# A change to a kernel

A Trainium2 kernel in Tile for eight cores. Each change is traced through the code before it is run; then its result is given, and at the end why.

## The reference

~~~python
import numpy as np
import jax
import jax.numpy as jnp
def _softmax(x, axis=-1):
    return jax.nn.softmax(x, axis=axis)
def _gelu(x):
    return jax.nn.gelu(x, approximate=True)
def _silu(x):
    return jax.nn.silu(x)
def _sigmoid(x):
    return jax.nn.sigmoid(x)
def _layernorm(x, axis=-1, eps=1e-5):
    m = jnp.mean(x, axis=axis, keepdims=True)
    v = jnp.var(x, axis=axis, keepdims=True)
    return (x - m) / jnp.sqrt(v + eps)
def _scatter_add(tgt, idx, src, axis=0):
    return tgt.at[idx].add(src)
def _segment_sum(src, seg, n):
    return jax.ops.segment_sum(src, seg, n)
kernel_name = 'mk_rec_standalone_d1_rec_572006'
def setup_float32(seed: int = 0):
    np.random.seed(seed)
    _w = jnp.asarray
    def _rec_inputs():
        import jax
        import jax.numpy as jnp
        _rk = jax.random.key(0)
        r_x = -0.000520686 + 1.00062 * jax.random.normal(jax.random.fold_in(_rk, 1), (1024, 512), jnp.float32)
        return r_x
    r_x = _rec_inputs()
    def _L0_rec_setup():
        import jax, jax.numpy as jnp
        import numpy as np
        FEATURE_SIZE = 512
        MODEL_SIZE = 512
        EMBEDDING_SIZE = 64
        BATCH = 4096
        key = jax.random.key(0)
        k_x, k_w, k_lw, k_lb = jax.random.split(key, 4)
        x = jax.random.normal(k_x, (BATCH, FEATURE_SIZE), dtype=jnp.float32)
        weight = jax.random.uniform(k_w, (EMBEDDING_SIZE, FEATURE_SIZE, MODEL_SIZE), dtype=jnp.float32)
        bound = 1.0 / np.sqrt(FEATURE_SIZE)
        lin_w = jax.random.uniform(k_lw, (MODEL_SIZE, FEATURE_SIZE), dtype=jnp.float32, minval=-bound, maxval=bound)
        lin_b = jax.random.uniform(k_lb, (MODEL_SIZE,), dtype=jnp.float32, minval=-bound, maxval=bound)
        return {'x': x, 'weight': weight, 'lin_w': lin_w, 'lin_b': lin_b}
    _L0_rec_all = _L0_rec_setup()
    _L0_rec_in = {k: v for k, v in _L0_rec_all.items() if k in ('weight', 'lin_w', 'lin_b', )}
    del _L0_rec_all
    return {
        "r_x": r_x,
        "L0_rec_weight": _L0_rec_in["weight"],
        "L0_rec_lin_w": _L0_rec_in["lin_w"],
        "L0_rec_lin_b": _L0_rec_in["lin_b"],
    }
def reference_float32(r_x, L0_rec_weight, L0_rec_lin_w, L0_rec_lin_b):
    import jax
    import jax.numpy as jnp
    def _L0_rec_ref(x, weight, lin_w, lin_b):
        import jax, jax.numpy as jnp
        import numpy as np
        FEATURE_SIZE = 512
        MODEL_SIZE = 512
        EMBEDDING_SIZE = 64
        BATCH = 4096
        out_lin = x @ lin_w.T + lin_b
        xv = jnp.einsum('bf,efm->bem', x, weight)
        zp = jnp.einsum('bf,efm->bem', jnp.square(x), jnp.square(weight))
        interaction = 0.5 * jnp.sum(jnp.square(xv) - zp, axis=1)
        return out_lin + interaction
    y = _L0_rec_ref(r_x, L0_rec_weight, L0_rec_lin_w, L0_rec_lin_b)
    return y
def setup_inputs():
    return {k: jnp.asarray(v).astype(jnp.bfloat16) for k, v in setup_float32(0).items()}
def reference(**inputs):
    out = reference_float32(**{k: v.astype(jnp.float32) for k, v in inputs.items()})
    return jax.tree.map(lambda v: v.astype(jnp.bfloat16), out)
~~~

## The kernel

This version passes the check below.

~~~python
from concourse import mybir
from concourse.masks import make_identity
BF = mybir.dt.bfloat16
F32 = mybir.dt.float32
ALU = mybir.AluOpType
ACTF = mybir.ActivationFunctionType
ENG = mybir.EngineType
M = 64
E = 64
NB = 8
EC = 8
NC = E // EC
WP = ((4, 5), (6, 7), (2, 3))
POOL_W = (4, 5, 6, 7)
POOL_SQ = (4, 5, 6, 7)
ACT_W = (0, 1, 2, 3)
DVE_W = (0, 1, 2, 3)
def input_shard_spec():
    ax = ("core_a", "core_b", "hbm")
    return {
        "L0_rec_weight": (None, None, ax),
        "L0_rec_lin_w": (ax, None),
        "L0_rec_lin_b": (ax,),
    }
def kernel(tc, ins, outs):
    nc = tc.nc
    x, w, lw, lb = (ins[k] for k in ("r_x", "L0_rec_weight", "L0_rec_lin_w", "L0_rec_lin_b"))
    out = outs[0]
    with (
        tc.sbuf_pool(name="const", bufs=1) as cp,
        tc.sbuf_pool(name="work", bufs=4) as wp,
        tc.sbuf_pool(name="squares", bufs=16) as sp,
        tc.sbuf_pool(name="mid", bufs=8) as mp,
        tc.sbuf_pool(name="mid2", bufs=6) as mp2,
        tc.sbuf_pool(name="w2", bufs=2) as qp,
        tc.sbuf_pool(name="held", bufs=2) as hp,
        tc.psum_pool(name="ps", bufs=7) as pp,
        tc.psum_pool(name="ps1", bufs=1) as pp1,
    ):
        ident = cp.tile([128, 128], BF, name="ident")
        half = cp.tile([128, 128], BF, name="half")
        zt = cp.tile([128, 256], BF, name="zt")
        xb = [cp.tile([128, 512], BF, name=f"xb{t}") for t in range(NB)]
        wt = [cp.tile([128, EC, 4, M], BF, name=f"wt{k}") for k in range(NC)]
        tw = [[cp.tile([128, EC, 2, M], BF, name=f"tw{g}_{i}") for i in range(4)] for g in range(len(WP))]
        lwn = cp.tile([M, 512], BF, name="lwn")
        bias = cp.tile([128, M], BF, name="bias")
        xT = [cp.tile([128, 4, 128], BF, name=f"xT{t}") for t in range(NB)]
        x2T = [cp.tile([128, 4, 128], BF, name=f"x2T{t}") for t in range(NB)]
        sx = [[cp.tile([128, 2, 128], BF, name=f"sx{i}_{j}") for j in range(4)] for i in range(NB // 2)]
        lwT = cp.tile([128, 4, M], BF, name="lwT")
        s2 = cp.tile([128, 4, M], BF, name="s2")
        wacc = cp.tile([128, 4 * M], F32, name="wacc")
        waccp = cp.tile([128, 4 * M], F32, name="waccp")
        sq0 = [cp.tile([128, EC, M], BF, name=f"sq0_{t}") for t in range(NB)]
        qd = [cp.tile([128, EC, M], BF, name=f"qd{i}") for i in range(3)]
        accb = cp.tile([128, 4, M], BF, name="accb")
        r2 = cp.tile([128, NB, M], F32, name="r2")
        res = cp.tile([128, NB, M], BF, name="res")
        every = cp.tile([128, NB, 8, M], BF, name="every")
        lz = pp1.tile([128, NB, M], F32, name="lz")
        tiny = cp.tile([128, 1], F32, name="tiny")
        V = nc.vector
        xv = x.rearrange("(t p) f -> t p f", p=128)
        def load_w(k, a, b):
            nc.sync.dma_start(
                out=wt[k][:, a:b].rearrange("p e c m -> p e (c m)"),
                in_=w[k * EC + a:k * EC + b].rearrange("e (p c) m -> p e (c m)", c=4),
            )
        def load_x(t):
            nc.sync.dma_start(out=xb[t][:], in_=xv[t])
        V.memset(zt[:], 0.0)
        with tc.manual_schedule(engines={ENG.SP}):
            load_x(0)
            load_w(0, 0, 2)
            load_w(0, 2, 4)
            load_x(1)
            load_w(0, 4, 8)
            for t in range(2, NB):
                load_x(t)
            for k in range(1, NC):
                load_w(k, 0, EC)
        make_identity(nc, ident[:])
        nc.gpsimd.tensor_scalar_mul(half[:], ident[:], 0.5)
        clk = {"pe": 11800.0, "dve": 11800.0, "act": 11800.0}
        chains = []
        later = []
        room = [450.0]
        LAT = 200.0
        DEP = 127.0
        def push(ops, ready=None, gate=None, prio=5):
            chains.append([clk["pe"] if ready is None else ready, list(ops), gate, prio])
        def dve_now(cost, ready, fn):
            run_dve(ready)
            fn()
            clk["dve"] = max(clk["dve"], ready) + cost
            return clk["dve"]
        def act_now(cost, ready, fn):
            run_act(ready)
            fn()
            clk["act"] = max(clk["act"], ready) + cost
            return clk["act"]
        def run_dve(until):
            while chains:
                ok = [ch for ch in chains if ch[2] is None or ch[2]()]
                if not ok:
                    return
                hit = [ch for ch in ok if ch[0] <= clk["dve"]]
                ch = min(hit, key=lambda c: c[3]) if hit else min(ok, key=lambda c: c[0])
                start = max(clk["dve"], ch[0])
                if start >= until:
                    return
                cost, fn = ch[1].pop(0)
                fn()
                clk["dve"] = start + cost
                ch[0] = clk["dve"] + DEP
                if not ch[1]:
                    chains.remove(ch)
        def run_act(until):
            while True:
                it = min(later, key=lambda c: c[0]) if later else None
                start = max(clk["act"], it[0]) if it else until
                if start < until:
                    later.remove(it)
                    clk["act"] = start + it[1]
                    it[2](clk["act"])
                elif not (until - clk["act"] > room[0] and until < 1e8 and act_extra()):
                    return
        def tick(dt):
            clk["pe"] += dt
            run_act(clk["pe"])
            run_dve(clk["pe"])
        def drain():
            while later or chains:
                n = len(later) + sum(len(c[1]) for c in chains)
                run_act(1e9)
                run_dve(1e9)
                assert n > len(later) + sum(len(c[1]) for c in chains)
        def transpose_x(t):
            ps = pp.tile([128, 512], F32, name="mm")
            pt = ps[:].bitcast(BF)[:, 0:512].rearrange("p (c b) -> p c b", c=4)
            for c in range(4):
                nc.tensor.transpose(pt[:, c], xb[t][:].rearrange("b (p c) -> b c p", c=4)[:, c, :], ident[:])
            if t == 0:
                V.tensor_copy(xT[t][:, 0:2], pt[:, 0:2])
                nc.scalar.copy(xT[t][:, 2:4], pt[:, 2:4])
            else:
                V.tensor_copy(xT[t][:], pt)
        pend = {t: [] for t in range(NB)}
        seen = set()
        def mms(t, k, dst, a=0, b=EC):
            for c in range(4):
                nc.tensor.matmul(dst, xT[t][:, c, :], wt[k][:, a:b, c, :], start=c == 0, stop=c == 3)
        done = [0] * NB
        quad = {}
        run = []
        ran = []
        def quad_ap(t):
            return qd[t % 3][:]
        def add_square(t, ap, ready):
            p = pend[t]
            p.append(ap)
            if t == NB - 2 and t in seen:
                prev = run[-1] if run else quad_ap(t)
                def more(prev=prev):
                    V.tensor_add(nxt[:], prev, ap)
                nxt = mp.tile([128, EC, M], BF, name="s")
                run.append(nxt[:])
                n = len(run)
                push(
                    [(335, lambda: (more(), ran.append(n)))], ready + LAT,
                    lambda: done[t] == 1 and len(ran) == n - 1, 1,
                )
                return
            if len(p) < 4:
                return
            s = [None, None, None]
            def pair(i):
                def f():
                    s[i] = mp.tile([128, EC, M], BF, name="s")
                    V.tensor_add(s[i][:], p[2 * i], p[2 * i + 1])
                return f
            def both():
                if t in quad:
                    s[2] = mp.tile([128, EC, M], BF, name="s")
                else:
                    quad[t] = s[2] = qd[t % 3]
                V.tensor_add(s[2][:], s[0][:], s[1][:])
                done[t] += 1
            pend[t] = []
            ops = [(335, pair(0)), (335, pair(1)), (335, both)]
            if t in seen:
                push(ops + final_ops(t, s), ready + LAT)
            elif t == NB - 1:
                push(ops + [(202, lambda: V.tensor_add(accb[:], s[2][:, 0:4], s[2][:, 4:8]))], ready + LAT)
            else:
                push(ops, ready + LAT)
            seen.add(t)
        def square(t, src, ready, cost=478):
            sq = sp.tile([128, EC, M], BF, name="sq")
            end = act_now(cost, ready, lambda: nc.scalar.activation(sq[:], src, ACTF.Square))
            add_square(t, sq[:], end)
        def std(t, k):
            ps = pp.tile([128, EC, M], F32, name="mm")
            mms(t, k, ps[:])
            square(t, ps[:], clk["pe"] + 1052 + LAT)
        def sums_x(i, eng):
            a1, a2 = xT[2 * i], xT[2 * i + 1]
            S1, S2, S3, S4 = sx[i]
            return [
                (202, lambda: eng.tensor_add(S1[:], a2[:, 0:2], a2[:, 2:4])),
                (202, lambda: eng.tensor_sub(S3[:], a1[:, 0:2], a2[:, 0:2])),
                (202, lambda: eng.tensor_sub(S2[:], S1[:], a1[:, 0:2])),
                (202, lambda: eng.tensor_sub(S4[:], a1[:, 2:4], S2[:])),
            ]
        def sums_w(g):
            ka, kb = WP[g]
            T1, T2, T3, T4 = tw[g]
            b1, b2 = wt[ka], wt[kb]
            return [
                (602, lambda: V.tensor_sub(T1[:], b2[:, :, 0:2], b1[:, :, 0:2])),
                (602, lambda: V.tensor_sub(T3[:], b2[:, :, 2:4], b2[:, :, 0:2])),
                (602, lambda: V.tensor_sub(T2[:], b2[:, :, 2:4], T1[:])),
                (602, lambda: V.tensor_sub(T4[:], b1[:, :, 2:4], T2[:])),
            ]
        def block(i, on_step, single=False):
            t1, t2 = 2 * i, 2 * i + 1
            S1, S2, S3, S4 = sx[i]
            st = [{} for _ in WP]
            def bank(g, nm):
                st[g][nm] = pp.tile([128, EC, M], F32, name="mm")
            def prod(g, nm, lhs, lc, rhs, rc, first):
                ps = st[g][nm]
                for c in range(2):
                    nc.tensor.matmul(
                        ps[:], lhs[:, lc + c, :], rhs[:, :, rc + c, :], start=first and c == 0, stop=c == 1,
                        skip_group_check=True,
                    )
            def snap(g, bk, nm):
                st[g][nm] = mp2.tile([128, EC, M], F32, name="snap")
                st[g][nm + "t"] = act_now(
                    478, clk["pe"] + 526 + LAT, lambda: nc.scalar.copy(st[g][nm][:], st[g][bk][:])
                )
            def combine(g, bk, nm, t):
                c = mp2.tile([128, EC, M], BF, name="cm")
                end = dve_now(
                    602, max(st[g][nm + "t"], clk["pe"]) + LAT,
                    lambda: V.tensor_add(c[:], st[g][bk][:], st[g][nm][:]),
                )
                def sq_of(e):
                    sq = sp.tile([128, EC, M], BF, name="sq")
                    nc.scalar.activation(sq[:], c[:], ACTF.Square)
                    add_square(t, sq[:], e)
                later.append([end + LAT, 520, sq_of])
            late = []
            def step():
                tick(526)
                for f in late:
                    f()
                late.clear()
                on_step()
            if single:
                g, (ka, kb) = 2, WP[2]
                for b in "ABC":
                    bank(g, b)
                prod(g, "A", xT[t1], 0, wt[ka], 0, True)
                snap(g, "A", "a")
                step()
                std(t1, 1)
                tick(1052)
                prod(g, "A", S2, 0, tw[g][1], 0, False)
                snap(g, "A", "b")
                step()
                prod(g, "B", S3, 0, tw[g][2], 0, True)
                step()
                prod(g, "C", xT[t1], 2, wt[ka], 2, True)
                late.append(lambda: combine(g, "C", "a", t1))
                step()
                prod(g, "A", S1, 0, tw[g][0], 0, False)
                snap(g, "A", "u")
                step()
                std(t2, 1)
                tick(1052)
                combine(g, "B", "u", t2)
                prod(g, "A", S4, 0, wt[kb], 2, False)
                square(t1, st[g]["A"][:], clk["pe"] + 526 + LAT)
                step()
                prod(g, "B", xT[t2], 2, tw[g][3], 0, False)
                late.append(lambda: combine(g, "B", "b", t2))
                step()
                return
            G = range(2)
            for g in G:
                bank(g, "A")
                prod(g, "A", xT[t1], 0, wt[WP[g][0]], 0, True)
                snap(g, "A", "a")
                step()
            for g in G:
                bank(g, "B")
                prod(g, "B", S3, 0, tw[g][2], 0, True)
                step()
            for g in G:
                prod(g, "A", S2, 0, tw[g][1], 0, False)
                snap(g, "A", "b")
                step()
            bank(0, "C")
            prod(0, "C", xT[t1], 2, wt[WP[0][0]], 2, True)
            step()
            late.append(lambda: combine(0, "C", "a", t1))
            for g in G:
                prod(g, "A", S1, 0, tw[g][0], 0, False)
                snap(g, "A", "u")
                step()
            bank(1, "C")
            prod(1, "C", xT[t1], 2, wt[WP[1][0]], 2, True)
            late.append(lambda: combine(0, "B", "u", t2))
            step()
            for g in G:
                prod(g, "A", S4, 0, wt[WP[g][1]], 2, False)
                square(t1, st[g]["A"][:], clk["pe"] + 526 + LAT)
                late.append((lambda: combine(1, "B", "u", t2)) if g == 0 else (lambda: combine(1, "C", "a", t1)))
                step()
            for g in G:
                prod(g, "B", xT[t2], 2, tw[g][3], 0, False)
                late.append(lambda g=g: combine(g, "B", "b", t2))
                step()
        def wsum_ops(k, q, eng, wa, first):
            h = qp.tile([128, 4, 4 * M], BF, name="wh" + ("v" if eng is V else "p"))
            h2 = qp.tile([128, 2, 4 * M], BF, name="wh2" + ("v" if eng is V else "p"))
            ops = [
                (602, lambda: eng.tensor_add(h[:], q[0][:], q[1][:])),
                (335, lambda: eng.tensor_add(h2[:], h[:, 0:2], h[:, 2:4])),
            ]
            if first:
                return ops + [(335, lambda: eng.tensor_add(wa[:], h2[:, 0], h2[:, 1]))]
            h3 = qp.tile([128, 4 * M], BF, name="wh3" + ("v" if eng is V else "p"))
            return ops + [
                (202, lambda: eng.tensor_add(h3[:], h2[:, 0], h2[:, 1])),
                (335, lambda: eng.tensor_add(wa[:], wa[:], h3[:])),
            ]
        def pool_wsq(k):
            wk = wt[k][:].rearrange("p e c m -> p e (c m)")
            q = [wp.tile([128, 4, 4 * M], BF, name="wqp") for _ in range(2)]
            for j in range(2):
                nc.gpsimd.tensor_mul(q[j][:], wk[:, 4 * j:4 * j + 4], wk[:, 4 * j:4 * j + 4])
            pool_sum(k, q)
        def pool_sum(k, q):
            for _, f in wsum_ops(k, q, nc.gpsimd, waccp, k == POOL_W[0]):
                f()
        act_q = [(k, j) for k in ACT_W for j in range(2)]
        wsd = [0, 0]
        def act_extra():
            if not act_q or clk["act"] < (15600 if act_q[0][0] else 13500) + 1600 * act_q[0][0]:
                return False
            k, j = act_q.pop(0)
            if j == 0:
                act_extra.q = [(hp if k in POOL_W else wp).tile([128, 4, 4 * M], BF, name="wq") for _ in range(2)]
            wk = wt[k][:].rearrange("p e c m -> p e (c m)")
            nc.scalar.activation(act_extra.q[j][:], wk[:, 4 * j:4 * j + 4], ACTF.Square)
            clk["act"] += 947
            end = clk["act"]
            if j == 1 and k in DVE_W:
                ops = wsum_ops(k, act_extra.q, V, wacc, k == DVE_W[0])
                ops[-1] = (335, lambda f=ops[-1][1]: (f(), wsd.__setitem__(0, wsd[0] + 1)))
                n = DVE_W.index(k)
                push(ops, end + LAT, lambda: wsd[0] == n)
            elif j == 1:
                pool_sum(k, act_extra.q)
                wsd[1] += 1
            return True
        def final_ops(t, s):
            r = {}
            def eight():
                r["e"] = mp.tile([128, EC, M], BF, name="s")
                V.tensor_add(r["e"][:], s[2][:], quad[t][:])
            def halves():
                r["h"] = wp.tile([128, 4, M], BF, name="h")
                V.tensor_add(r["h"][:], r["e"][:, 0:4], r["e"][:, 4:8])
            def red():
                r["r"] = wp.tile([128, M], F32, name="r")
                V.tensor_reduce(
                    r["r"][:], r["h"][:].rearrange("p e m -> p m e"), axis=mybir.AxisListType.X, op=ALU.add
                )
            def scale():
                V.scalar_tensor_tensor(
                    out=r2[:, t], in0=r["r"][:], scalar=0.5, in1=bias[:], op0=ALU.mult, op1=ALU.add
                )
                done[t] += 1
            return [(335, eight), (202, halves), (335, red), (135, scale)]
        ov = out.rearrange("(t p) n -> p t n", p=128)
        def send(cc, sem, a, b):
            ev = every[:, a:b]
            cc.remote_dma_broadcast_einops(ev, res[:, a:b], remote_sem=sem, repeat="R p t f -> S p t R f")
            cc.wait_inc(sem, 16, acquire=[ev])
            nc.sync.dma_start(out=ov[:, a:b, :], in_=ev.rearrange("p t r m -> p t (r m)"))
        def finish(cc, sem, a, b):
            V.tensor_add(res[:, a:b], r2[:, a:b], lz[:, a:b])
            send(cc, sem, a, b)
        with tc.manual_schedule(engines={ENG.PE, ENG.Activation, ENG.DVE, ENG.Pool}):
            nc.scalar.activation(tiny[:], zt[:, 0:1], ACTF.Square)
            nc.scalar.dma_start(out=lwn[:], in_=lw[:, :])
            nc.scalar.dma_start(out=bias[:], in_=lb[None, :].to_broadcast([128, M]))
            def warm(n):
                for _ in range(n):
                    nc.tensor.matmul(
                        lz[:].rearrange("p t m -> p (t m)")[:, 0:256], zt[:, 0:128], zt[:], start=True, stop=True
                    )
            warm(9)
            transpose_x(0)
            for t in range(NB):
                ps = pp.tile([128, EC, M], F32, name="mm")
                if t == 0:
                    warm(2)
                    mms(t, 0, ps[:, 0:2], 0, 2)
                    mms(t, 0, ps[:, 2:4], 2, 4)
                    transpose_x(1)
                    mms(t, 0, ps[:, 4:8], 4, 8)
                else:
                    for u in {1: (2,), 2: (3, 4)}.get(t, (t + 2,)):
                        if u < NB:
                            transpose_x(u)
                    mms(t, 0, ps[:])
                end = act_now(
                    478, clk["pe"] + 1700 + LAT,
                    lambda: nc.scalar.activation(sq0[t][:], ps[:], ACTF.Square),
                )
                if t < NB - 1:
                    add_square(t, sq0[t][:], end)
                if t == 3:
                    push(sums_x(0, V))
                    push(sums_w(2), 20400, None, 1)
                tick((2100, 2000, 1300)[min(t, 2)])
                nc.gpsimd.tensor_mul(x2T[t][:], xT[t][:], xT[t][:])
            psl = pp.tile([128, 512], F32, name="mm")
            pl = psl[:].bitcast(BF)[:, 0:4 * M].rearrange("p (c m) -> p c m", c=4)
            for c in range(4):
                nc.tensor.transpose(
                    pl[:, c], lwn[:].rearrange("m (p c) -> m c p", c=4)[:, c, :], ident[0:M, 0:M]
                )
            V.tensor_copy(lwT[:], pl)
            for k in POOL_SQ:
                pool_wsq(k)
                if POOL_SQ.index(k) < 3:
                    for _, f in sums_x(POOL_SQ.index(k) + 1, nc.gpsimd):
                        f()
            def nothing():
                pass
            with tc.collective(replica_groups=[list(range(8))], shared_outs=[every[:]], sems=4) as cc:
                for i in range(NB // 2):
                    t1, t2 = 2 * i, 2 * i + 1
                    if i < 3:
                        if i == 0:
                            push(sums_w(0), 23500, None, 2)
                            push(sums_w(1), 26800, None, 2)
                        room[0] = 150.0
                        block(i, nothing, True)
                        if i == 2:
                            wsm = qp.tile([128, 4 * M], F32, name="wsm")
                            push([
                                (335, lambda: V.tensor_add(wsm[:], wacc[:], waccp[:])),
                                (202, lambda: V.tensor_scalar_mul(s2[:].rearrange("p c m -> p (c m)"), wsm[:], -0.5)),
                            ], clk["pe"] + 2500, lambda: wsd == [len(DVE_W), len(POOL_W) - len(POOL_SQ)])
                        room[0] = 900.0
                        block(i, nothing)
                        room[0] = 450.0
                        continue
                    count = [0]
                    def skinny():
                        u = count[0]
                        count[0] += 1
                        if u >= NB:
                            return
                        clk["pe"] += 264
                        for c in range(4):
                            nc.tensor.matmul(lz[:, u], xT[u][:, c, :], lwT[:, c, :], start=c == 0, stop=False)
                        for c in range(4):
                            nc.tensor.matmul(lz[:, u], x2T[u][:, c, :], s2[:, c, :], start=False, stop=c == 3)
                    def send_part(sem, a, b):
                        assert all(d == 3 for d in done[a:b]), done
                        finish(cc, cc.sems[sem], a, b)
                    def on_step():
                        skinny()
                        if count[0] == 5:
                            push([(290, lambda: send_part(0, 0, 4))], clk["pe"] + 300, lambda: min(done[0:4]) == 3)
                        if count[0] == 8:
                            push([(203, lambda: send_part(1, 4, 6))], clk["pe"] + 300, lambda: min(done[4:6]) == 3)
                    block(i, on_step)
                    for k in (1, 2, 3):
                        std(t1, k)
                        tick(1052)
                    fin_b = pp.tile([128, 512], F32, name="mm")
                    fin = [fin_b[:, M * j:M * j + M] for j in range(2)]
                    pre = wp.tile([128, 2, M], F32, name="pre")
                    push([(203, lambda: V.tensor_add(
                        pre[:], lz[:, t1:NB], bias[:].unsqueeze(1).to_broadcast([128, 2, M])
                    ))])
                    h6 = wp.tile([128, 4, M], BF, name="h")
                    push(
                        [(202, lambda: V.tensor_add(h6[:], run[3][:, 0:4], run[3][:, 4:8]))],
                        clk["pe"] + 1300, lambda: len(ran) == 4, 1,
                    )
                    def fin_sum(j, parts):
                        for n, p in enumerate(parts):
                            nc.tensor.matmul(fin[j], half[:], p, start=n == 0, stop=n == len(parts) - 1)
                    s01 = mp.tile([128, EC, M], BF, name="s")
                    h01 = wp.tile([128, 4, M], BF, name="h")
                    sq = [sp.tile([128, EC, M], BF, name="sq") for _ in range(3)]
                    for k in (1, 2):
                        ps = pp.tile([128, EC, M], F32, name="mm")
                        mms(t2, k, ps[:])
                        end = act_now(
                            478, clk["pe"] + 1052 + LAT,
                            lambda: nc.scalar.activation(sq[k - 1][:], ps[:], ACTF.Square),
                        )
                        if k == 1:
                            push([
                                (335, lambda: V.tensor_add(s01[:], sq0[t2][:], sq[0][:])),
                                (202, lambda: V.tensor_add(h01[:], s01[:, 0:4], s01[:, 4:8])),
                            ], end + LAT, None, 2)
                        tick(1052)
                    drain()
                    for a, b in ((0, 6), (6, 8)):
                        ps = pp.tile([128, EC, M], F32, name="mm")
                        mms(t2, 3, ps[:, a:b], a, b)
                        nc.scalar.activation(sq[2][:, a:b], ps[:, a:b], ACTF.Square)
                        if a == 0:
                            fin_sum(0, [h6[:, e] for e in range(4)])
                            V.tensor_add(res[:, t1], pre[:, 0], fin[0])
                            send(cc, cc.sems[2], t1, t2)
                    parts = [accb[:, e] for e in range(4)] + [sq[1][:, e] for e in range(8)]
                    parts += [h01[:, e] for e in range(4)] + [sq[2][:, e] for e in range(8)]
                    fin_sum(1, parts)
                    V.tensor_add(res[:, t2], pre[:, 1], fin[1])
                    send(cc, cc.sems[3], t2, NB)
~~~

## The check

Each version is built for the chip and then run in the instruction-level simulator with its race detector on. The run must end, and the outputs must be finite and agree with the reference within bounds. A version can fail by a data race, a semaphore race, a deadlock, NaN or inf, wrong values, a read of memory that it has not written, or a refusal by the build. The simulator fills memory that was never written with NaN and refuses most reads of bytes that still belong to an earlier tile. Tile gives a tile its slot at its first write; tiles of one tag take their slots in the order in which the code first writes them, while other ready work may be reordered; a deadlock over slots is found when the kernel is built. The race detector takes semaphore waits and drains, with what follows from them, as order. Queue order serves between TensorE's matmuls and transposes, except in the row-tile case below; on another engine it does not order a compute instruction's write after an earlier compute instruction's read, whatever the distance. It also counts as data races, when nothing orders them, two engines on one PSUM bank and 32-partition quadrant, reads included; two matmuls from different row tiles of one tiling mode into one bank and quadrant; and two Pool instructions in which different Q7 cores both read or both write the same 16 partitions, the cores being counted from each operand's start partition. A wait on an engine's compute instruction covers its earlier compute instructions. Most reads of SBUF or PSUM bytes last written under another tensor's name are refused, padding included.

## Change 1, to the kernel above

~~~diff
--- before.py
+++ after.py
@@ -11,6 +11,7 @@
 EC = 8
 NC = E // EC
 WP = ((4, 5), (6, 7), (2, 3))
+THIRD = (1, 2)
 POOL_W = (4, 5, 6, 7)
 POOL_SQ = (4, 5, 6, 7)
 ACT_W = (0, 1, 2, 3)
@@ -89,7 +90,18 @@
         LAT = 200.0
         DEP = 127.0
         def push(ops, ready=None, gate=None, prio=5):
-            chains.append([clk["pe"] if ready is None else ready, list(ops), gate, prio])
+            ch = [clk["pe"] if ready is None else ready, list(ops), gate, prio]
+            chains.append(ch)
+            return ch
+        def force(ch):
+            while ch[1]:
+                cost, fn = ch[1].pop(0)
+                start = max(clk["dve"], ch[0])
+                fn()
+                clk["dve"] = start + cost
+                ch[0] = clk["dve"] + DEP
+            if ch in chains:
+                chains.remove(ch)
         def dve_now(cost, ready, fn):
             run_dve(ready)
             fn()
@@ -350,7 +362,7 @@
         act_q = [(k, j) for k in ACT_W for j in range(2)]
         wsd = [0, 0]
         def act_extra():
-            if not act_q or clk["act"] < (15600 if act_q[0][0] else 13500) + 1600 * act_q[0][0]:
+            if not act_q or clk["act"] < (16250 if act_q[0][0] else 13500) + 1590 * act_q[0][0]:
                 return False
             k, j = act_q.pop(0)
             if j == 0:
@@ -428,7 +440,6 @@
                     add_square(t, sq0[t][:], end)
                 if t == 3:
                     push(sums_x(0, V))
-                    push(sums_w(2), 20400, None, 1)
                 tick((2100, 2000, 1300)[min(t, 2)])
                 nc.gpsimd.tensor_mul(x2T[t][:], xT[t][:], xT[t][:])
             psl = pp.tile([128, 512], F32, name="mm")
@@ -440,8 +451,8 @@
             V.tensor_copy(lwT[:], pl)
             for k in POOL_SQ:
                 pool_wsq(k)
-                if POOL_SQ.index(k) < 3:
-                    for _, f in sums_x(POOL_SQ.index(k) + 1, nc.gpsimd):
+                if k == 5:
+                    for _, f in sums_x(3, nc.gpsimd):
                         f()
             def nothing():
                 pass
@@ -450,16 +461,27 @@
                     t1, t2 = 2 * i, 2 * i + 1
                     if i < 3:
                         if i == 0:
-                            push(sums_w(0), 23500, None, 2)
-                            push(sums_w(1), 26800, None, 2)
-                        room[0] = 150.0
-                        block(i, nothing, True)
+                            push(sums_w(0), 24400, None, 2)
+                            push(sums_w(1), 27500, None, 2)
+                            xs = {1: push(sums_x(1, V), clk["pe"] + 5000), 2: push(sums_x(2, V), clk["pe"] + 18000)}
+                            tws = push(sums_w(2), clk["pe"] + 6000)
+                        elif i < 3:
+                            force(xs[i])
+                            force(tws)
+                        room[0] = 300.0
+                        if i in THIRD:
+                            block(i, nothing, True)
+                        else:
+                            for k in (1, 2, 3):
+                                for t in (t1, t2):
+                                    std(t, k)
+                                    tick(1052)
                         if i == 2:
                             wsm = qp.tile([128, 4 * M], F32, name="wsm")
-                            push([
+                            wsc = push([
                                 (335, lambda: V.tensor_add(wsm[:], wacc[:], waccp[:])),
                                 (202, lambda: V.tensor_scalar_mul(s2[:].rearrange("p c m -> p (c m)"), wsm[:], -0.5)),
-                            ], clk["pe"] + 2500, lambda: wsd == [len(DVE_W), len(POOL_W) - len(POOL_SQ)])
+                            ], clk["pe"] + 4500, lambda: wsd == [len(DVE_W), len(POOL_W) - len(POOL_SQ)])
                         room[0] = 900.0
                         block(i, nothing)
                         room[0] = 450.0
@@ -479,11 +501,18 @@
                         assert all(d == 3 for d in done[a:b]), done
                         finish(cc, cc.sems[sem], a, b)
                     def on_step():
+                        steps[0] += 1
+                        if steps[0] == 2:
+                            assert wsd == [len(DVE_W), len(POOL_W) - len(POOL_SQ)], wsd
+                            force(wsc)
+                        if steps[0] < 4:
+                            return
                         skinny()
                         if count[0] == 5:
                             push([(290, lambda: send_part(0, 0, 4))], clk["pe"] + 300, lambda: min(done[0:4]) == 3)
                         if count[0] == 8:
                             push([(203, lambda: send_part(1, 4, 6))], clk["pe"] + 300, lambda: min(done[4:6]) == 3)
+                    steps = [0]
                     block(i, on_step)
                     for k in (1, 2, 3):
                         std(t1, k)
~~~

### Trace

1. Hunks in order.
   - `THIRD = (1, 2)` is a new constant.
   - `push` returns its chain, and `force` empties a chain at once, ignoring its gate.
   - The `act_extra` thresholds become 16250 + 1590k, touching tag `wq` and `wsd`.
   - `push(sums_w(2), 20400, None, 1)` is removed from the first loop.
   - Pool keeps only `sums_x(3)`, after k == 5.
   - For i == 0, `sums_w(0)` and `sums_w(1)` are ready at 24400 and 27500. `xs` and `tws` are pushed and forced at i = 1, 2. Pair 0 uses six `std` calls instead of the single block. `wsc` is kept by name.
   - `on_step` asserts `wsd`, forces `wsc` at step 2, and starts `skinny` at step 4.

2. Does `force` corrupt the list? It pops from `ch[1]`, the same list object `run_dve` pops from, so no operation is issued twice. `ch in chains` compares lists. A finished chain has an empty `ch[1]`, and `run_dve` removes such chains immediately, so no other empty chain can match. A second `force(tws)` at i = 2 does nothing.

3. Is the assert on `wsd` met? The ACT clock by hand:
   - t=0 ends at 14178. At t=1 the gap is 1622, so (0,0) and (0,1) run, and ACT reaches 16550.
   - t=2: 16550 < 17840, so nothing extra; ACT 18278. t=3 takes (1,0), 19703. t=4 takes (1,1), 21128. t=5 takes (2,0), 22553.
   - t=6 has a gap of 447, below 450, so nothing. t=7 takes (2,1), 24903.
   - In the pair 0 loop the second `std` has a gap of 574 > 300 and takes (3,0). The fourth takes (3,1), ending at 28481.

   `act_q` is then empty. All four k are in `DVE_W`, so `wsd[1]` stays 0 and `len(POOL_W) - len(POOL_SQ)` is 0. The last weight sum still has to be issued by DVE, which step 5 times.

4. Is a `wq` slot reused before its reader is issued? There are four slots, two per k. (2,0) needs the first sum of k=0, ready at 16272 and issued by the tick to 17200. (3,0) is issued with PE at 24752 and needs k=1's sum, ready at 20850 and issued before that. Both readers precede the reuse.

5. Are `tw[0]` and `tw[1]` written in code before `block(0, nothing)` reads them? PE stands at 23700 after the first loop and at 23700 + 6·1052 = 30012 when the block starts. DVE, alternating with the k=2 weight sum:
   - `sums_w(0)` starts its four operations at about 24400, 25604, 26541 and 27345.
   - `sums_w(1)` starts at about 28282, 29086, 29890 and 30694; `xs[1]` fills the gaps and ends near 31498.

   The first read of `tw[1][2]` (T3) is traced at PE 31590, `tw[1][1]` (T2) at 32642, and `tw[1][0]` and `tw[1][3]` later. All four writes are issued first. `sx[0]` was pushed at t=3 and is long done. `tws` then runs from about 31498 to 35647 among k=3's sum and a combine. The combines then hold DVE until about 38657, and the last operation of k=3's sum follows near 38992. That is far before block 3, so `wsd == [4, 0]` there and the assert holds.

6. Are `tw[2]`, `sx[1]` and `sx[2]` written before the single blocks? `force(xs[i])` and `force(tws)` precede `block(i, nothing, True)`, so any remainder is issued there. `sx[3]` is issued on Pool ahead of the collective. The operations on `sx[1]` and `sx[2]` move to VectorE as bf16 adds in SBUF, the form `sums_x(0, V)` already has, with no operand in PSUM.

7. Does pair 0 still give eight squares per t? Each t gets sq0 plus three `std` squares, which pushes the first chain. The block gives t1 two A squares and two C combines, and t2 four B combines. That is eight, so `done` reaches 3. Chunks 1, 2, 3 come from `std` and 4 to 7 from the block, so the sum is complete.

8. Can delayed DVE chains exhaust `sq` (16 slots)? At the end of block 0 the first chains of t=0 and t=1 are still unissued: 6 `std` squares plus 8 block squares give 14. The `std(2, 1)` of the next single block makes 15. The next new square follows a combine at PE about 40532. By then the pair adds of t=0 and t=1 have been issued (39000 to 40000) and free 6. The peak is 15 of 16, so no ACT write waits on a DVE reader that sits behind a later ACT snap. Later pairs have the single blocks as before. DVE's own work there grows only by `xs[2]`, 808, so 14 or so live squares is the estimate.

9. Could `qd[t % 3]` be overwritten early? `qd[0]` passes from t=0 to t=3. The t=0 final chain is pushed near 38000 and t=3's first chain near 45000. Ties in priority go to the older chain, with t=1's final and t=2's chain in between, so `eight` of t=0 is issued first. The same order puts t=0's first `both` ahead of its final `both`. `s` (8 slots) sees two chains alternating, at most about six live tiles.

10. PSUM tag `mm`, seven slots: each `std` bank has its ACT read issued at once. Block 0 then needs six banks (A, B, C for two g). All their readers are issued before the next single block begins, because the last `late` runs inside the last `step()`. Snaps number six in block 0, equal to `bufs=6`, and each is read by a combine issued in the block.

11. Block 3 has 14 steps. `skinny` runs at steps 4 to 14, so u = 0..7 falls at steps 4 to 11. `count[0] == 5` comes at step 8 with lz 0..4 written, and `== 8` at step 11 with all eight written. `send_part` is gated on `done`, and `pre` reads `lz` after the block. `s2` is written by `force(wsc)` at step 2, before the first read at step 4. Its inputs are `waccp`, issued earlier on Pool, and `wacc`, complete by step 5. `steps` is bound before `block` is called.

12. Does skipping the gate in `force(wsc)` open a DVE–Pool cycle? Pool's remaining work ahead of the collective is `x2T`, its own squares and `sums_x(3)`, which need only `xT`, written early by V and, for half of `xT[0]`, by ScalarE. None of these Pool instructions waits on a later DVE one. The `lz` bank is shared by PE writes and VectorE reads, a pair the Trainium skill's PSUM page says collides on one bank and quadrant. Every one of these accesses is an ordinary tile access that Tile orders, as the earlier `finish` reads were.

13. Weighing: no certain fault was found. The riskiest new accesses are the matmuls reading `tw[1]` in block 0, closed by `push(sums_w(1), 27500, None, 2)` being issued before PE 31590, and the `sq` peak of 15 of 16. The remaining doubt is an unsimulated backlog in later pairs that could turn a slot wait into a deadlock. The forecast is a pass.

Verdict before the run: it passes the check (chance of passing: 86 in 100).

### Result

The version passed the check.

## Why change 1 passed

A near version read memory that it had not written, or went out of bounds:

~~~text
concourse.bass_interp.WorkerFailure: Worker process crashed during simulation: 1 (exit code 1), 2 (exit code 1), 3 (exit code 1), 4 (exit code 1), 5 (exit code 1), 6 (exit code 1), 7 (exit code 1), 8 (exit code 1)
Worker 1 raised RuntimeError: Attempt to read data for sbuf tensor tw2_1_149 (id: 34) accessed memory that's uninitialized
(The other workers' errors are in this exception's `raised`, and on stderr.)
~~~

From that version to this one (the hunks that bear on the fault; 4 others are left out):

~~~diff
--- before.py
+++ after.py
@@ -91,5 +91,16 @@
         DEP = 127.0
         def push(ops, ready=None, gate=None, prio=5):
-            chains.append([clk["pe"] if ready is None else ready, list(ops), gate, prio])
+            ch = [clk["pe"] if ready is None else ready, list(ops), gate, prio]
+            chains.append(ch)
+            return ch
+        def force(ch):
+            while ch[1]:
+                cost, fn = ch[1].pop(0)
+                start = max(clk["dve"], ch[0])
+                fn()
+                clk["dve"] = start + cost
+                ch[0] = clk["dve"] + DEP
+            if ch in chains:
+                chains.remove(ch)
         def dve_now(cost, ready, fn):
             run_dve(ready)
@@ -453,5 +464,9 @@
                             push(sums_w(0), 24400, None, 2)
                             push(sums_w(1), 27500, None, 2)
-                            push(sums_x(1, V), clk["pe"] + 5000)
+                            xs = {1: push(sums_x(1, V), clk["pe"] + 5000), 2: push(sums_x(2, V), clk["pe"] + 18000)}
+                            tws = push(sums_w(2), clk["pe"] + 6000)
+                        elif i < 3:
+                            force(xs[i])
+                            force(tws)
                         room[0] = 300.0
                         if i in THIRD:
@@ -462,8 +477,7 @@
                                     std(t, k)
                                     tick(1052)
-                            push(sums_w(2))
                         if i == 2:
                             wsm = qp.tile([128, 4 * M], F32, name="wsm")
-                            push([
+                            wsc = push([
                                 (335, lambda: V.tensor_add(wsm[:], wacc[:], waccp[:])),
                                 (202, lambda: V.tensor_scalar_mul(s2[:].rearrange("p c m -> p (c m)"), wsm[:], -0.5)),
~~~

The change drops `push(sums_w(2), 20400, None, 1)` from the first loop, so the writes of `tw[2]` must be issued elsewhere before `block(i, nothing, True)` reads them at i = 1. Whatever the clock model has not yet issued by then comes after the matmuls in code order. The message names `tw2_1`, which fits the first read of that group, `prod(g, "A", S2, 0, tw[g][1], 0, False)`.

The near version queued `push(sums_w(2))` only after the six `std` calls of pair 0, with default priority. It stood behind older chains and the block's combines, and nothing emptied it, so the read reached bytes nobody had written.

This version queues `tws = push(sums_w(2), clk["pe"] + 6000)` with ready time 29700, ahead of the k = 3 weight sum and the square chains in the list, and calls `force(tws)` before the single block. Recounted, its four operations start at 31296, 32100, 33304 and 34241, while the single block starts at PE 37376. So `force` is a guarantee here, not the rescuer. Likewise `force(xs[i])` covers `sx[1]` and `sx[2]`.

The rule comes from the message and the check: the bytes of a tensor that a matmul reads must be written before the read in the order traced. The pass shows the simulator result only; no chip run is shown.

The trace in hindsight. The forecast was right. Step 6 decided it: both `force` calls precede the single block.

False in step 5: "28282, 29086, 29890 and 30694". Priority 2 wins at 27947, giving 27947, 28884, 29688 and 30492. "ends near 31498" is 32100; "from about 31498 to 35647" is 31296 to 34843, and no combine falls inside it: the first one follows. The conclusions stand.

Step 12's "need only `xT`" is wrong: Pool's squares read `wt`, and the `waccp` sums are omitted. Step 1's "16250 + 1590k" leaves out 13500 for k = 0; step 3's clock is right.

Step 8's counts are too high: four combine squares still wait in `later` when block 0 ends, so its 14 is 10, `std(2, 1)` makes 13, and the peak there is 14, not the 15 of 16 that step 13 repeats. Steps 8 and 9 rest partly on estimates for later pairs; the pass settles that backlog doubt.

To carry over. When a change moves the writes of a buffer into a deferred queue driven by a modelled clock, check that a line before the first reader empties that queue, or recount the queue's order, priorities included.
